# A change to a kernel

A Trainium2 kernel in Tile for eight cores. Each change is traced through the code before it is run; then its result is given, and at the end why.

## The inputs

From the reference program:

~~~python
kernel_name = 'mk_macaron_d1_jaxref_r8_3406a5'
~~~

The reference program's inputs, by name, type and shape, before any split over the cores:

~~~text
L0_attn_x: bfloat16 [4, 512, 128]
L0_attn_Wq: bfloat16 [128, 1024]
L0_attn_Wk: bfloat16 [128, 1024]
L0_attn_Wv: bfloat16 [128, 1024]
L0_attn_Wo: bfloat16 [1024, 128]
L0_ffn_router_w: bfloat16 [128, 8]
L0_ffn_w1: bfloat16 [8, 128, 128]
L0_ffn_w2: bfloat16 [8, 128, 128]
L0_ffn_shared_gate_up: bfloat16 [128, 256]
L0_ffn_shared_down: bfloat16 [128, 128]
L0_ffn_shared_gate_w: bfloat16 [128, 1]
~~~

## The kernel

This version passes the check below.

~~~python
import concourse.bass as bass
import concourse.tile as tile
from concourse import mybir
from concourse.masks import make_identity
F32 = mybir.dt.float32
BF = mybir.dt.bfloat16
H = mybir.dt.float16
ALU = mybir.AluOpType
ACT = mybir.ActivationFunctionType
AX = mybir.AxisListType
BIG = 1.0e30
def input_shard_spec():
    return {"L0_attn_x": (("core_a", "core_b"), None, None)}
def kernel(tc, ins, outs):
    nc = tc.nc
    out = outs[0]
    x_d = ins["L0_attn_x"]
    with (
        tc.tile_pool(name="const", bufs=1) as cp,
        tc.tile_pool(name="work", bufs=2) as wp,
        tc.tile_pool(name="psum", bufs=1, space=bass.MemoryType.PSUM) as pp,
    ):
        pid = nc.partition_id()
        half = pid & 1
        x_sb = cp.tile([128, 4, 128], BF, name="x_sb")
        nc.sync.dma_start(out=x_sb[:], in_=x_d[0].rearrange("(p t) d -> p t d", p=128))
        rw = cp.tile([128, 9], BF, name="rw")
        nc.scalar.dma_start(out=rw[:, 0:8], in_=ins["L0_ffn_router_w"][:, :])
        nc.scalar.dma_start(out=rw[:, 8:9], in_=ins["L0_ffn_shared_gate_w"][:, :])
        w1 = cp.tile([128, 8, 128], BF, name="w1")
        nc.sync.dma_start(out=w1[:], in_=ins["L0_ffn_w1"].rearrange("e d f -> d e f"))
        sgu = cp.tile([128, 256], BF, name="sgu")
        nc.sync.dma_start(out=sgu[:], in_=ins["L0_ffn_shared_gate_up"][:, :])
        w2 = cp.tile([128, 8, 128], BF, name="w2")
        nc.sync.dma_start(out=w2[:], in_=ins["L0_ffn_w2"].rearrange("e f d -> f e d"))
        sd = cp.tile([128, 128], BF, name="sd")
        nc.sync.dma_start(out=sd[:], in_=ins["L0_ffn_shared_down"][:, :])
        wq = cp.tile([128, 1024], BF, name="wq")
        nc.sync.dma_start(out=wq[:], in_=ins["L0_attn_Wq"][:, :])
        wk = cp.tile([128, 1024], BF, name="wk")
        nc.sync.dma_start(out=wk[:], in_=ins["L0_attn_Wk"][:, :])
        wv = cp.tile([128, 1024], BF, name="wv")
        nc.sync.dma_start(out=wv[:], in_=ins["L0_attn_Wv"][:, :])
        wo = cp.tile([128, 8, 128], BF, name="wo")
        nc.sync.dma_start(out=wo[:], in_=ins["L0_attn_Wo"].rearrange("(p r) n -> r p n", r=128))
        nc.scalar.preload_act_table_set("natural_log_exp_and_others")
        ident = cp.tile([128, 128], H, name="ident")
        make_identity(nc, ident[:])
        id2 = cp.tile([128, 64], H, name="id2")
        nc.gpsimd.tensor_copy(id2[0:64, :], ident[0:64, 0:64])
        nc.gpsimd.tensor_copy(id2[64:128, :], ident[64:128, 64:128])
        ind8 = cp.tile([128, 8], H, name="ind8")
        ind8f = cp.tile([128, 8], F32, name="ind8f")
        nc.vector.tensor_reduce(out=ind8f[:], in_=ident[:].rearrange("p (j i) -> p j i", i=16), axis=AX.X, op=ALU.add)
        nc.vector.tensor_copy(ind8[:], ind8f[:])
        indP = cp.tile([128, 64, 16], H, name="indP")
        nc.gpsimd.tensor_copy(indP[:], id2[:].unsqueeze(2).to_broadcast([128, 64, 16]))
        NG = 64
        rst = cp.tile([128, NG], F32, name="rst")
        nc.vector.memset(rst[:], 0.0)
        nc.vector.memset(rst[:].rearrange("p (a j) -> p a j", j=8)[:, :, 0:1], -BIG)
        msk1 = cp.tile([128, NG], F32, name="msk1")
        nc.vector.memset(msk1[:], 1.0)
        nc.vector.memset(msk1[:].rearrange("p (a j) -> p a j", j=8)[:, :, 0:1], 0.0)
        last = {}
        def after(a, b):
            tc.add_manual_dep(a.ins, b.ins.name, mybir.DependencyInfo(mybir.DependencyClass.NoSync, mybir.DependencyReason.DATA), reason="order")
        def load_set(name):
            i = nc.scalar.preload_act_table_set(name)
            if "act" in last:
                after(i, last["act"])
            last["set"] = i
        def act(*a, **k):
            i = nc.scalar.activation(*a, **k)
            if "set" in last:
                after(i, last["set"])
            last["act"] = i
            return i
        def layernorm(xin, T, nm):
            st = wp.tile([128, T, 6], F32, name=f"st_{nm}")
            mv = wp.tile([128, T, 2], F32, name=f"mv_{nm}")
            for t in range(T):
                nc.vector.bn_stats(out=st[:, t, :], in_=xin[:, t, :])
            for t in range(T):
                nc.vector.bn_aggr(out=mv[:, t, :], in_=st[:, t, :])
            rs = wp.tile([128, T], F32, name=f"rs_{nm}")
            ve = wp.tile([128, T], F32, name=f"ve_{nm}")
            nc.vector.tensor_scalar(out=ve[:], in0=mv[:, :, 1], scalar1=1e-5, scalar2=None, op0=ALU.add)
            act(rs[:], ve[:], ACT.Ln)
            act(rs[:], rs[:], ACT.Exp, scale=-0.5)
            if nm != "b":
                load_set("silu_and_others")
            xn = wp.tile([128, T, 128], H, name=f"xn_{nm}")
            for t in range(T):
                nc.vector.tensor_scalar(out=xn[:, t, :], in0=xin[:, t, :], scalar1=mv[:, t, 0:1], scalar2=rs[:, t:t + 1], op0=ALU.subtract, op1=ALU.mult)
            ps = pp.tile([128, T * 128], H, name=f"tp_{nm}", tag="m")
            for t in range(T):
                nc.tensor.transpose(ps[:, t * 128:(t + 1) * 128], xn[:, t, :], ident[:])
            xnT = wp.tile([128, T * 128], H, name=f"xnT_{nm}")
            nc.vector.tensor_copy(xnT[:], ps[:])
            return xnT
        def ffn(xnT, T, nm):
            n = T * 128
            lgp = pp.tile([128, T, 9], F32, name=f"lg_{nm}", tag="m")
            for t in range(T):
                nc.tensor.matmul(lgp[:, t, :], lhsT=xnT[:, t * 128:(t + 1) * 128], rhs=rw[:], start=True, stop=True)
            L = wp.tile([128, T, 9], F32, name=f"L_{nm}")
            nc.vector.tensor_copy(L[:], lgp[:])
            m8 = wp.tile([128, T, 8], F32, name=f"m8_{nm}")
            for t in range(T):
                nc.vector.max(out=m8[:, t, :], in_=L[:, t, 0:8])
            ex = wp.tile([128, T, 8], F32, name=f"ex_{nm}")
            nc.vector.tensor_tensor(out=ex[:], in0=L[:, :, 0:8], in1=m8[:, :, 0:1].to_broadcast([128, T, 8]), op=ALU.subtract)
            th = wp.tile([128, T, 9], F32, name=f"th_{nm}")
            act(th[:, :, 0:8], ex[:], ACT.Tanh, scale=0.5)
            act(th[:, :, 8:9], L[:, :, 8:9], ACT.Tanh, scale=0.5)
            dn = wp.tile([128, T, 8], F32, name=f"dn_{nm}")
            nc.vector.tensor_scalar(out=dn[:], in0=th[:, :, 0:8], scalar1=-1.0, scalar2=1.0, op0=ALU.mult, op1=ALU.add)
            nc.vector.reciprocal(dn[:], dn[:])
            nc.vector.scalar_tensor_tensor(out=ex[:], in0=th[:, :, 0:8], scalar=1.0, in1=dn[:], op0=ALU.add, op1=ALU.mult)
            den = wp.tile([128, T, 1], F32, name=f"den_{nm}")
            nc.vector.tensor_reduce(out=den[:], in_=ex[:], axis=AX.X, op=ALU.add)
            nc.vector.tensor_scalar(out=den[:], in0=den[:], scalar1=2.0, scalar2=None, op0=ALU.mult)
            rec = wp.tile([128, T, 1], F32, name=f"rec_{nm}")
            nc.vector.reciprocal(rec[:], den[:])
            mk = wp.tile([128, T, 8], F32, name=f"mk_{nm}")
            nc.vector.tensor_tensor(out=mk[:], in0=L[:, :, 0:8], in1=m8[:, :, 1:2].to_broadcast([128, T, 8]), op=ALU.is_ge)
            nc.vector.tensor_tensor(out=mk[:], in0=mk[:], in1=rec[:, :, 0:1].to_broadcast([128, T, 8]), op=ALU.mult)
            cw = wp.tile([128, T, 9], H, name=f"cw_{nm}")
            nc.vector.tensor_tensor(out=cw[:, :, 0:8], in0=ex[:], in1=mk[:], op=ALU.mult)
            nc.vector.tensor_scalar(out=cw[:, :, 8:9], in0=th[:, :, 8:9], scalar1=0.25, scalar2=0.25, op0=ALU.mult, op1=ALU.add)
            ec = 1024 // n
            y = pp.tile([128, T, 128], F32, name=f"y_{nm}", tag="o")
            def cbt(es):
                cb = pp.tile([128, len(es), n], H, name=f"cb_{nm}", tag="S", bufs=2)
                for i, e in enumerate(es):
                    for t in range(T):
                        nc.tensor.transpose(cb[:, i, t * 128:(t + 1) * 128], cw[:, t, e:e + 1].to_broadcast([128, 128]), ident[:])
                return cb
            def down(hc, es):
                for i, e in enumerate(es):
                    for t in range(T):
                        nc.tensor.matmul(y[:, t, :], lhsT=hc[:, i, t * 128:(t + 1) * 128], rhs=(w2[:, e, :] if e < 8 else sd[:]), start=(e == 0 and t == 0), stop=(e == 8), skip_group_check=True)
            for e0 in range(0, 8, ec):
                es = list(range(e0, e0 + ec))
                h = pp.tile([128, ec, n], F32, name=f"h_{nm}", tag="ST", bufs=2)
                for i, e in enumerate(es):
                    nc.tensor.matmul(h[:, i, :], lhsT=w1[:, e, :], rhs=xnT[:], start=True, stop=True)
                s = wp.tile([128, ec, n], H, name=f"s_{nm}", bufs=3)
                act(s[:], h[:], ACT.Silu)
                cb = cbt(es)
                hc = wp.tile([128, ec, n], H, name=f"hc_{nm}", bufs=3)
                nc.vector.tensor_tensor(out=hc[:], in0=s[:], in1=cb[:], op=ALU.mult)
                down(hc, es)
            gu = pp.tile([128, 2, n], F32, name=f"gu_{nm}", tag="ST", bufs=2)
            for i in range(2):
                nc.tensor.matmul(gu[:, i, :], lhsT=sgu[:, i * 128:(i + 1) * 128], rhs=xnT[:], start=True, stop=True)
            sg = wp.tile([128, n], H, name=f"sg_{nm}")
            act(sg[:], gu[:, 0, :], ACT.Silu)
            if nm == "a":
                load_set("natural_log_exp_and_others")
            su = wp.tile([128, n], H, name=f"su_{nm}")
            nc.vector.tensor_tensor(out=su[:], in0=sg[:], in1=gu[:, 1, :], op=ALU.mult)
            cb = cbt([8])
            hc = wp.tile([128, 1, n], H, name=f"hcs_{nm}")
            nc.vector.tensor_tensor(out=hc[:], in0=su[:].unsqueeze(1), in1=cb[:], op=ALU.mult)
            down(hc, [8])
            return y
        warm = cp.tile([128, 512], H, name="warm")
        nc.vector.memset(warm[:].bitcast(F32), 0.0)
        wps = pp.tile([128, 512], F32, name="wps", tag="o")
        for _ in range(10):
            nc.tensor.matmul(wps[:], lhsT=warm[:, 0:128], rhs=warm[:], start=True, stop=True)
        xnT = layernorm(x_sb, 4, "a")
        y1 = ffn(xnT, 4, "a")
        x1 = cp.tile([128, 4, 128], F32, name="x1")
        nc.vector.tensor_tensor(out=x1[:], in0=y1[:], in1=x_sb[:], op=ALU.add)
        x2T = layernorm(x1, 4, "b")
        QT = cp.tile([128, 8, 256], H, name="QT")
        KT = cp.tile([128, 8, 512], H, name="KT")
        V = cp.tile([128, 4, 16, 64], H, name="V")
        xq = wp.tile([128, 256], H, name="xq")
        nc.vector.tensor_copy(xq[:], x2T[:, bass.ds(half * 256, 256)])
        x1o = wp.tile([128, 2, 128], F32, name="x1o")
        nc.vector.tensor_copy(x1o[:], x1[:, bass.ds(half * 2, 2), :])
        def projqk(p0):
            q = pp.tile([128, 4, 256], F32, name="pq", tag="ST", bufs=2)
            for i in range(4):
                nc.tensor.matmul(q[:, i, :], lhsT=wq[:, (p0 + i) * 128:(p0 + i + 1) * 128], rhs=xq[:], start=True, stop=True)
            nc.scalar.activation(QT[:, p0:p0 + 4, :], q[:], ACT.Copy, scale=0.125)
            for a in range(2):
                k = pp.tile([128, 2, 512], F32, name="pk", tag="ST", bufs=2)
                for i in range(2):
                    p = p0 + 2 * a + i
                    nc.tensor.matmul(k[:, i, :], lhsT=wk[:, p * 128:(p + 1) * 128], rhs=x2T[:], start=True, stop=True)
                nc.scalar.copy(KT[:, p0 + 2 * a:p0 + 2 * a + 2, :], k[:])
        def projv(kt):
            v = pp.tile([128, 2, 512], F32, name="pv", tag="ST", bufs=2)
            for i in range(2):
                nc.tensor.matmul(v[:, i, :], lhsT=x2T[:, kt * 128:(kt + 1) * 128], rhs=wv[:, i * 512:(i + 1) * 512], start=True, stop=True)
            nc.scalar.copy(V[:, kt, :, :].rearrange("p h d -> p (h d)"), v[:].rearrange("p a b -> p (a b)"))
        projqk(0)
        projqk(4)
        for kt in range(4):
            projv(kt)
        oT = cp.tile([128, 8, 256], H, name="oT")
        gt = [None] * 4
        def stage_a(G):
            bm = wp.tile([128, 2, 2, 2, 8], F32, name="bm", bufs=2)
            for i in range(2):
                p = 2 * G + i
                for par in range(2):
                    for qt in range(2):
                        rows = slice(par * 64, par * 64 + 64)
                        S = pp.tile([128, 512], F32, name="S", tag="S", bufs=2)
                        nc.tensor.matmul(S[:], lhsT=QT[rows, p, qt * 128:(qt + 1) * 128], rhs=KT[rows, p, :], start=True, stop=True)
                        nc.vector.tensor_reduce(out=bm[:, qt, par, i, :], in_=S[:].rearrange("p (t j i) -> p j t i", j=8, i=16), axis=AX.XY, op=ALU.max)
            m = wp.tile([128, NG], F32, name="m", bufs=2)
            nc.vector.tensor_tensor_scan(out=m[:], data0=rst[:], data1=bm[:].rearrange("p a b c d -> p (a b c d)"), initial=-BIG, op0=ALU.add, op1=ALU.max)
            gn = wp.tile([128, 2, 2, 8, 8], H, name="gn", bufs=2)
            nc.gpsimd.memset(gn[:], 0.0)
            gsl = gn[:, :, :, 2 * G:2 * G + 2, :]
            m4 = m[:].rearrange("p (a b c d) -> p a b c d", a=2, b=2, c=2)
            for a in range(2):
                nc.vector.tensor_scalar(out=gsl[:, a], in0=m4[:, a], scalar1=-1.0, scalar2=None, op0=ALU.mult)
            d1 = wp.tile([128, NG], F32, name="d1", bufs=2)
            d2 = wp.tile([128, NG], F32, name="d2", bufs=2)
            nc.gpsimd.memset(d1[:], 0.0)
            nc.gpsimd.memset(d2[:], -BIG)
            d14 = d1[:].rearrange("p (a b c d) -> p a b c d", a=2, b=2, c=2)
            d24 = d2[:].rearrange("p (a b c d) -> p a b c d", a=2, b=2, c=2)
            for a in range(2):
                nc.gpsimd.tensor_tensor(out=d14[:, a, :, :, 1:8], in0=m4[:, a, :, :, 0:7], in1=gsl[:, a, :, :, 1:8], op=ALU.add)
                nc.gpsimd.tensor_tensor(out=d24[:, a, :, :, 1:8], in0=gsl[:, a, :, :, 1:8], in1=gsl[:, a, :, :, 0:7], op=ALU.subtract)
            al = wp.tile([128, NG], F32, name="al", bufs=2)
            act(al[:], d2[:], ACT.Exp)
            gp = pp.tile([128, 256], H, name="gp", tag="m")
            for qt in range(2):
                nc.tensor.transpose(gp[:, qt * 128:(qt + 1) * 128], gn[:, qt].rearrange("p b c d -> p (b c d)"), ident[:])
            gT = wp.tile([128, 256], H, name="gT", bufs=2)
            nc.vector.tensor_copy(gT[:], gp[:])
            gt[G] = (gT, d1, al)
        def stage_b(G):
            gT, d1, al = gt[G]
            PTs = []
            rp = pp.tile([128, 2, 2, 2, 8], F32, name="rp", tag="m")
            for i in range(2):
                p = 2 * G + i
                PT = wp.tile([128, 2, 4, 256], H, name="PT", bufs=4)
                for kk in range(2):
                    st = pp.tile([128, 2, 2, 256], F32, name="st", tag="ST", bufs=2)
                    for k1 in range(2):
                        kt = 2 * kk + k1
                        for par in range(2):
                            rows = slice(par * 64, par * 64 + 64)
                            nc.tensor.matmul(st[:, par, k1, :], lhsT=KT[rows, p, kt * 128:(kt + 1) * 128], rhs=QT[rows, p, :], start=True, stop=False)
                        for par in range(2):
                            rows = slice(par * 64, par * 64 + 64)
                            nc.tensor.matmul(st[:, par, k1, :], lhsT=indP[rows, 8 * p:8 * p + 8, :].rearrange("p j i -> p (j i)"), rhs=gT[rows, :], start=False, stop=True)
                    act(PT[:, :, 2 * kk:2 * kk + 2, :], st[:], ACT.Exp)
                for par in range(2):
                    for qt in range(2):
                        for kt in range(4):
                            nc.tensor.matmul(rp[:, qt, par, i, :], lhsT=PT[:, par, kt, qt * 128:(qt + 1) * 128], rhs=ind8[:], start=(kt == 0), stop=(kt == 3))
                PTs.append(PT)
            l = wp.tile([128, NG], F32, name="l", bufs=2)
            nc.vector.tensor_tensor_scan(out=l[:], data0=al[:], data1=rp[:].rearrange("p a b c d -> p (a b c d)"), initial=0.0, op0=ALU.mult, op1=ALU.add)
            ln = wp.tile([128, NG], F32, name="ln", bufs=2)
            act(ln[:], l[:], ACT.Ln)
            e = wp.tile([128, NG], F32, name="e", bufs=2)
            nc.gpsimd.tensor_tensor(out=e[:], in0=d1[:], in1=ln[:], op=ALU.subtract)
            C = wp.tile([128, NG], F32, name="C", bufs=2)
            nc.vector.tensor_tensor_scan(out=C[:], data0=msk1[:], data1=e[:], initial=0.0, op0=ALU.mult, op1=ALU.add)
            lw = wp.tile([128, NG // 8, 8], F32, name="lw", bufs=2)
            C3 = C[:].rearrange("p (a j) -> p a j", j=8)
            nc.gpsimd.tensor_tensor(out=lw[:], in0=C3[:, :, 7:8].to_broadcast([128, NG // 8, 8]), in1=C3, op=ALU.subtract)
            nc.gpsimd.tensor_tensor(out=lw[:], in0=lw[:], in1=ln[:].rearrange("p (a j) -> p a j", j=8), op=ALU.subtract)
            w = wp.tile([128, 2, 2, 2, 8], H, name="w", bufs=2)
            act(w[:].rearrange("p a b c d -> p (a b c d)"), lw[:].rearrange("p a j -> p (a j)"), ACT.Exp)
            w16 = wp.tile([128, 2, 2, 2, 128], H, name="w16", bufs=2)
            nc.gpsimd.tensor_copy(w16[:].rearrange("p a b c (j i) -> p (a b c j) i", i=16), w[:].rearrange("p a b c d -> p (a b c d)").unsqueeze(2).to_broadcast([128, NG, 16]))
            W = pp.tile([128, 2, 2, 256], H, name="W", tag="m")
            for i in range(2):
                for par in range(2):
                    for qt in range(2):
                        nc.tensor.transpose(W[:, i, par, qt * 128:(qt + 1) * 128], w16[:, qt, par, i, :], ident[:])
            for i in range(2):
                p = 2 * G + i
                PT = PTs[i]
                for par in range(2):
                    nc.vector.tensor_tensor(out=PT[:, par], in0=PT[:, par], in1=W[:, i, par, :].unsqueeze(1).to_broadcast([128, 4, 256]), op=ALU.mult)
                op = pp.tile([128, 256], F32, name="op", tag="o")
                for kt in range(4):
                    for par in range(2):
                        h = 2 * p + par
                        nc.tensor.matmul(op[par * 64:par * 64 + 64, :], lhsT=V[:, kt, h, :], rhs=PT[:, par, kt, :], start=(kt == 0), stop=(kt == 3))
                nc.scalar.copy(oT[:, p, :], op[:])
        stage_a(0)
        for G in range(4):
            if G < 3:
                stage_a(G + 1)
            stage_b(G)
        ap = pp.tile([128, 2, 128], F32, name="ap", tag="o")
        for qt in range(2):
            for p in range(8):
                nc.tensor.matmul(ap[:, qt, :], lhsT=oT[:, p, qt * 128:(qt + 1) * 128], rhs=wo[:, p, :], start=(p == 0), stop=(p == 7))
        x2 = cp.tile([128, 2, 128], F32, name="x2")
        nc.vector.tensor_tensor(out=x2[:], in0=ap[:], in1=x1o[:], op=ALU.add)
        x3T = layernorm(x2, 2, "c")
        y3 = ffn(x3T, 2, "c")
        mine = cp.tile([128, 2, 128], BF, name="mine")
        nc.vector.tensor_tensor(out=mine[:], in0=y3[:], in1=x2[:], op=ALU.add)
        every = cp.tile([128, 8, 256], BF, name="every")
        with tc.collective(replica_groups=[list(range(8))], shared_outs=[every[:]], sems=1) as cc:
            (recv,) = cc.sems
            inc = cc.remote_dma_broadcast_einops(every[:], mine[:].rearrange("p t d -> p (t d)"), remote_sem=recv, repeat="R p f -> S p R f")
            cc.wait_inc(recv, 16, acquire=[every[:]])
        nc.sync.dma_start(
            out=out.rearrange("b (p h t) d -> p b h (t d)", p=128, h=2),
            in_=every[:].rearrange("p (b h) f -> p b h f", h=2),
        )
~~~

## The check

Each version is built for the chip and then run in the instruction-level simulator with its race detector on. The run must end, and the outputs must be finite and agree with the reference within bounds. A version can fail by a data race, a semaphore race, a deadlock, NaN or inf, wrong values, a read of memory that it has not written, or a refusal by the build. The simulator fills memory that was never written with NaN and refuses most reads of bytes that still belong to an earlier tile. Tile gives a tile its slot at its first write; tiles of one tag take their slots in the order in which the code first writes them, while other ready work may be reordered; a deadlock over slots is found when the kernel is built.

## Change 1, to the kernel above

~~~diff
--- before.py
+++ after.py
@@ -46,22 +46,31 @@
         nc.scalar.preload_act_table_set("natural_log_exp_and_others")
         ident = cp.tile([128, 128], H, name="ident")
         make_identity(nc, ident[:])
-        id2 = cp.tile([128, 64], H, name="id2")
-        nc.gpsimd.tensor_copy(id2[0:64, :], ident[0:64, 0:64])
-        nc.gpsimd.tensor_copy(id2[64:128, :], ident[64:128, 64:128])
         ind8 = cp.tile([128, 8], H, name="ind8")
         ind8f = cp.tile([128, 8], F32, name="ind8f")
         nc.vector.tensor_reduce(out=ind8f[:], in_=ident[:].rearrange("p (j i) -> p j i", i=16), axis=AX.X, op=ALU.add)
         nc.vector.tensor_copy(ind8[:], ind8f[:])
-        indP = cp.tile([128, 64, 16], H, name="indP")
-        nc.gpsimd.tensor_copy(indP[:], id2[:].unsqueeze(2).to_broadcast([128, 64, 16]))
-        NG = 64
+        indP = cp.tile([128, 8, 16], H, name="indP")
+        nc.gpsimd.memset(indP[:], 0.0)
+        for r0 in (0, 64):
+            nc.gpsimd.tensor_copy(indP[r0:r0 + 8], ident[r0:r0 + 8, r0:r0 + 8].unsqueeze(2).to_broadcast([8, 8, 16]))
+        NG = 32
         rst = cp.tile([128, NG], F32, name="rst")
         nc.vector.memset(rst[:], 0.0)
         nc.vector.memset(rst[:].rearrange("p (a j) -> p a j", j=8)[:, :, 0:1], -BIG)
-        msk1 = cp.tile([128, NG], F32, name="msk1")
-        nc.vector.memset(msk1[:], 1.0)
-        nc.vector.memset(msk1[:].rearrange("p (a j) -> p a j", j=8)[:, :, 0:1], 0.0)
+        gns, dds, abs_ = [], [], []
+        for k in range(2):
+            gn = cp.tile([128, 2, 2, 64], H, name=f"gn{k}")
+            nc.gpsimd.memset(gn[:], 0.0)
+            gns.append(gn)
+            dd = cp.tile([128, 2, 4, 8], F32, name=f"dd{k}")
+            nc.gpsimd.memset(dd[:], -BIG)
+            dds.append(dd)
+        for k in range(3):
+            ab = cp.tile([128, 3, 4, 8], F32, name=f"ab{k}")
+            nc.gpsimd.memset(ab[:], 0.0)
+            nc.gpsimd.memset(ab[:, 2, :, 7:8], 1.0)
+            abs_.append(ab)
         last = {}
         def after(a, b):
             tc.add_manual_dep(a.ins, b.ins.name, mybir.DependencyInfo(mybir.DependencyClass.NoSync, mybir.DependencyReason.DATA), reason="order")
@@ -183,127 +192,154 @@
         nc.vector.tensor_copy(xq[:], x2T[:, bass.ds(half * 256, 256)])
         x1o = wp.tile([128, 2, 128], F32, name="x1o")
         nc.vector.tensor_copy(x1o[:], x1[:, bass.ds(half * 2, 2), :])
-        def projqk(p0):
-            q = pp.tile([128, 4, 256], F32, name="pq", tag="ST", bufs=2)
-            for i in range(4):
+        def projq(p0, n):
+            q = pp.tile([128, n, 256], F32, name="pq", tag="ST", bufs=2)
+            for i in range(n):
                 nc.tensor.matmul(q[:, i, :], lhsT=wq[:, (p0 + i) * 128:(p0 + i + 1) * 128], rhs=xq[:], start=True, stop=True)
-            nc.scalar.activation(QT[:, p0:p0 + 4, :], q[:], ACT.Copy, scale=0.125)
-            for a in range(2):
-                k = pp.tile([128, 2, 512], F32, name="pk", tag="ST", bufs=2)
-                for i in range(2):
-                    p = p0 + 2 * a + i
-                    nc.tensor.matmul(k[:, i, :], lhsT=wk[:, p * 128:(p + 1) * 128], rhs=x2T[:], start=True, stop=True)
-                nc.scalar.copy(KT[:, p0 + 2 * a:p0 + 2 * a + 2, :], k[:])
+            nc.scalar.activation(QT[:, p0:p0 + n, :], q[:], ACT.Copy, scale=0.125)
+        def projk(p0, n, eng):
+            k = pp.tile([128, n, 512], F32, name="pk", tag="ST", bufs=2)
+            for i in range(n):
+                nc.tensor.matmul(k[:, i, :], lhsT=wk[:, (p0 + i) * 128:(p0 + i + 1) * 128], rhs=x2T[:], start=True, stop=True)
+            eng(KT[:, p0:p0 + n, :], k[:])
         def projv(kt):
             v = pp.tile([128, 2, 512], F32, name="pv", tag="ST", bufs=2)
             for i in range(2):
                 nc.tensor.matmul(v[:, i, :], lhsT=x2T[:, kt * 128:(kt + 1) * 128], rhs=wv[:, i * 512:(i + 1) * 512], start=True, stop=True)
             nc.scalar.copy(V[:, kt, :, :].rearrange("p h d -> p (h d)"), v[:].rearrange("p a b -> p (a b)"))
-        projqk(0)
-        projqk(4)
-        for kt in range(4):
-            projv(kt)
         oT = cp.tile([128, 8, 256], H, name="oT")
-        gt = [None] * 4
-        def stage_a(G):
-            bm = wp.tile([128, 2, 2, 2, 8], F32, name="bm", bufs=2)
-            for i in range(2):
-                p = 2 * G + i
+        St, bmt, mt, gTt, PTt, rpt, lt, czt, Wt = {}, {}, {}, {}, {}, {}, {}, {}, {}
+        def S(p, k):
+            qt, par = divmod(k, 2)
+            rows = slice(par * 64, par * 64 + 64)
+            St[p, k] = pp.tile([128, 512], F32, name="S", tag="S", bufs=2)
+            nc.tensor.matmul(St[p, k][:], lhsT=QT[rows, p, qt * 128:(qt + 1) * 128], rhs=KT[rows, p, :], start=True, stop=True)
+        def red(p, k):
+            if k == 0:
+                bmt[p] = wp.tile([128, 4, 8], F32, name="bm", bufs=2)
+            nc.vector.tensor_reduce(out=bmt[p][:, k, :], in_=St[p, k][:].rearrange("p (t j i) -> p j t i", j=8, i=16), axis=AX.XY, op=ALU.max)
+        def maxes(p):
+            m = wp.tile([128, NG], F32, name="m", bufs=2)
+            nc.vector.tensor_tensor_scan(out=m[:], data0=rst[:], data1=bmt[p][:].rearrange("p a j -> p (a j)"), initial=-BIG, op0=ALU.add, op1=ALU.max)
+            g = gns[p % 2][:].rearrange("p a b s -> p (a b) s")[:, :, 0:8]
+            m3 = m[:].rearrange("p (a j) -> p a j", j=8)
+            nc.vector.tensor_scalar(out=g, in0=m3, scalar1=-1.0, scalar2=None, op0=ALU.mult)
+            dd = dds[p % 2]
+            nc.gpsimd.tensor_tensor(out=dd[:, 0, :, 1:8], in0=g[:, :, 1:8], in1=g[:, :, 0:7], op=ALU.subtract)
+            nc.gpsimd.tensor_tensor(out=dd[:, 1, :, 0:7], in0=m3[:, :, 0:7], in1=g[:, :, 1:8], op=ALU.add)
+        def gtr(p):
+            gp = pp.tile([128, 2, 128], H, name="gp", tag="m")
+            for qt in range(2):
+                nc.tensor.transpose(gp[:, qt, :], gns[p % 2][:, qt].rearrange("p b s -> p (b s)"), ident[:])
+            gTt[p] = wp.tile([128, 256], H, name="gT", bufs=2)
+            nc.scalar.copy(gTt[p][:], gp[:].rearrange("p a b -> p (a b)"))
+            act(abs_[p % 3][:, 0:2], dds[p % 2][:], ACT.Exp)
+        def prob(p, kk):
+            if kk == 0:
+                PTt[p] = wp.tile([128, 2, 4, 256], H, name="PT", bufs=4)
+            st = pp.tile([128, 2, 2, 256], F32, name="st", tag="ST", bufs=2)
+            for k1 in range(2):
+                kt = 2 * kk + k1
                 for par in range(2):
-                    for qt in range(2):
-                        rows = slice(par * 64, par * 64 + 64)
-                        S = pp.tile([128, 512], F32, name="S", tag="S", bufs=2)
-                        nc.tensor.matmul(S[:], lhsT=QT[rows, p, qt * 128:(qt + 1) * 128], rhs=KT[rows, p, :], start=True, stop=True)
-                        nc.vector.tensor_reduce(out=bm[:, qt, par, i, :], in_=S[:].rearrange("p (t j i) -> p j t i", j=8, i=16), axis=AX.XY, op=ALU.max)
-            m = wp.tile([128, NG], F32, name="m", bufs=2)
-            nc.vector.tensor_tensor_scan(out=m[:], data0=rst[:], data1=bm[:].rearrange("p a b c d -> p (a b c d)"), initial=-BIG, op0=ALU.add, op1=ALU.max)
-            gn = wp.tile([128, 2, 2, 8, 8], H, name="gn", bufs=2)
-            nc.gpsimd.memset(gn[:], 0.0)
-            gsl = gn[:, :, :, 2 * G:2 * G + 2, :]
-            m4 = m[:].rearrange("p (a b c d) -> p a b c d", a=2, b=2, c=2)
-            for a in range(2):
-                nc.vector.tensor_scalar(out=gsl[:, a], in0=m4[:, a], scalar1=-1.0, scalar2=None, op0=ALU.mult)
-            d1 = wp.tile([128, NG], F32, name="d1", bufs=2)
-            d2 = wp.tile([128, NG], F32, name="d2", bufs=2)
-            nc.gpsimd.memset(d1[:], 0.0)
-            nc.gpsimd.memset(d2[:], -BIG)
-            d14 = d1[:].rearrange("p (a b c d) -> p a b c d", a=2, b=2, c=2)
-            d24 = d2[:].rearrange("p (a b c d) -> p a b c d", a=2, b=2, c=2)
-            for a in range(2):
-                nc.gpsimd.tensor_tensor(out=d14[:, a, :, :, 1:8], in0=m4[:, a, :, :, 0:7], in1=gsl[:, a, :, :, 1:8], op=ALU.add)
-                nc.gpsimd.tensor_tensor(out=d24[:, a, :, :, 1:8], in0=gsl[:, a, :, :, 1:8], in1=gsl[:, a, :, :, 0:7], op=ALU.subtract)
-            al = wp.tile([128, NG], F32, name="al", bufs=2)
-            act(al[:], d2[:], ACT.Exp)
-            gp = pp.tile([128, 256], H, name="gp", tag="m")
+                    rows = slice(par * 64, par * 64 + 64)
+                    nc.tensor.matmul(st[:, par, k1, :], lhsT=KT[rows, p, kt * 128:(kt + 1) * 128], rhs=QT[rows, p, :], start=True, stop=False)
+                for par in range(2):
+                    rows = slice(par * 64, par * 64 + 64)
+                    nc.tensor.matmul(st[:, par, k1, :], lhsT=indP[rows].rearrange("p j i -> p (j i)"), rhs=gTt[p][rows, :], start=False, stop=True)
+            act(PTt[p][:, :, 2 * kk:2 * kk + 2, :], st[:], ACT.Exp)
+        def rsum(p, kk):
+            if kk == 0:
+                rpt[p] = pp.tile([128, 4, 8], F32, name="rp", tag="o")
+            for c in range(4):
+                qt, par = divmod(c, 2)
+                for kt in (2 * kk, 2 * kk + 1):
+                    nc.tensor.matmul(rpt[p][:, c, :], lhsT=PTt[p][:, par, kt, qt * 128:(qt + 1) * 128], rhs=ind8[:], start=(kt == 0 and c == 0), stop=(kt == 3), skip_group_check=True)
+        def lscan(p):
+            l = wp.tile([128, NG], F32, name="l", bufs=2)
+            ab = abs_[p % 3]
+            nc.vector.tensor_tensor_scan(out=l[:], data0=ab[:, 0].rearrange("p a j -> p (a j)"), data1=rpt[p][:].rearrange("p a j -> p (a j)"), initial=0.0, op0=ALU.mult, op1=ALU.add)
+            cz = wp.tile([128, 2, NG], F32, name="cz", bufs=2)
+            nc.gpsimd.tensor_tensor(out=cz[:], in0=ab[:, 1:3].rearrange("p k a j -> p k (a j)"), in1=l[:].unsqueeze(1).to_broadcast([128, 2, NG]), op=ALU.divide)
+            czt[p] = cz
+        def wscan(p):
+            w = wp.tile([128, NG], H, name="w", bufs=2)
+            cz = czt[p]
+            nc.vector.tensor_tensor_scan(out=w[:, ::-1], data0=cz[:, 0, ::-1], data1=cz[:, 1, ::-1], initial=0.0, op0=ALU.mult, op1=ALU.add)
+            w16 = wp.tile([128, 4, 128], H, name="w16", bufs=2)
+            nc.gpsimd.tensor_copy(w16[:].rearrange("p a (j i) -> p (a j) i", i=16), w[:].unsqueeze(2).to_broadcast([128, NG, 16]))
+            czt[p] = w16
+        def wtr(p):
+            Wt[p] = pp.tile([128, 2, 256], H, name="W", tag="m")
+            for c in range(4):
+                qt, par = divmod(c, 2)
+                nc.tensor.transpose(Wt[p][:, par, qt * 128:(qt + 1) * 128], czt[p][:, c, :], ident[:])
+        def wmul(p, par):
+            PT = PTt[p]
+            nc.vector.tensor_tensor(out=PT[:, par], in0=PT[:, par], in1=Wt[p][:, par, :].unsqueeze(1).to_broadcast([128, 4, 256]), op=ALU.mult)
+        def pv(p):
+            o = pp.tile([128, 256], F32, name="op", tag="o")
+            for kt in range(4):
+                for par in range(2):
+                    nc.tensor.matmul(o[par * 64:par * 64 + 64, :], lhsT=V[:, kt, 2 * p + par, :], rhs=PTt[p][:, par, kt, :], start=(kt == 0), stop=(kt == 3))
+            nc.scalar.copy(oT[:, p, :], o[:])
+        NP = 8
+        extra = {
+            0: [lambda: projk(1, 1, nc.scalar.copy), lambda: projk(2, 2, nc.scalar.copy), lambda: projq(2, 2)],
+            1: [lambda: projv(0), lambda: projv(1)],
+            2: [lambda: projv(2), lambda: projv(3), lambda: projk(4, 2, nc.scalar.copy)],
+            3: [lambda: projq(4, 4)],
+            4: [lambda: projk(6, 2, nc.scalar.copy)],
+        }
+        projq(0, 2)
+        projk(0, 1, nc.vector.tensor_copy)
+        S(0, 0)
+        S(0, 1)
+        ap = None
+        for t in range(NP + 3):
+            A, B, C, D = t < NP, 0 <= t - 1 < NP, 0 <= t - 2 < NP, 0 <= t - 3 < NP
+            ex = extra.get(t, [])
+            if B:
+                gtr(t - 1)
+                prob(t - 1, 0)
+                prob(t - 1, 1)
+            if A:
+                red(t, 0)
+                S(t, 2)
+            if C:
+                wscan(t - 2)
+            if A:
+                red(t, 1)
+                S(t, 3)
+            if D:
+                pv(t - 3)
+            if C:
+                wtr(t - 2)
+            for f in ex:
+                f()
+            if A:
+                red(t, 2)
+            if C:
+                wmul(t - 2, 0)
+            if B:
+                rsum(t - 1, 0)
+            if t + 1 < NP:
+                S(t + 1, 0)
+            if A:
+                red(t, 3)
+            if B:
+                rsum(t - 1, 1)
+            if C:
+                wmul(t - 2, 1)
+            if t + 1 < NP:
+                S(t + 1, 1)
+            if A:
+                maxes(t)
+            if B:
+                lscan(t - 1)
+        ap = pp.tile([128, 2, 128], F32, name="ap", tag="S", bufs=2)
+        for p in range(8):
             for qt in range(2):
-                nc.tensor.transpose(gp[:, qt * 128:(qt + 1) * 128], gn[:, qt].rearrange("p b c d -> p (b c d)"), ident[:])
-            gT = wp.tile([128, 256], H, name="gT", bufs=2)
-            nc.vector.tensor_copy(gT[:], gp[:])
-            gt[G] = (gT, d1, al)
-        def stage_b(G):
-            gT, d1, al = gt[G]
-            PTs = []
-            rp = pp.tile([128, 2, 2, 2, 8], F32, name="rp", tag="m")
-            for i in range(2):
-                p = 2 * G + i
-                PT = wp.tile([128, 2, 4, 256], H, name="PT", bufs=4)
-                for kk in range(2):
-                    st = pp.tile([128, 2, 2, 256], F32, name="st", tag="ST", bufs=2)
-                    for k1 in range(2):
-                        kt = 2 * kk + k1
-                        for par in range(2):
-                            rows = slice(par * 64, par * 64 + 64)
-                            nc.tensor.matmul(st[:, par, k1, :], lhsT=KT[rows, p, kt * 128:(kt + 1) * 128], rhs=QT[rows, p, :], start=True, stop=False)
-                        for par in range(2):
-                            rows = slice(par * 64, par * 64 + 64)
-                            nc.tensor.matmul(st[:, par, k1, :], lhsT=indP[rows, 8 * p:8 * p + 8, :].rearrange("p j i -> p (j i)"), rhs=gT[rows, :], start=False, stop=True)
-                    act(PT[:, :, 2 * kk:2 * kk + 2, :], st[:], ACT.Exp)
-                for par in range(2):
-                    for qt in range(2):
-                        for kt in range(4):
-                            nc.tensor.matmul(rp[:, qt, par, i, :], lhsT=PT[:, par, kt, qt * 128:(qt + 1) * 128], rhs=ind8[:], start=(kt == 0), stop=(kt == 3))
-                PTs.append(PT)
-            l = wp.tile([128, NG], F32, name="l", bufs=2)
-            nc.vector.tensor_tensor_scan(out=l[:], data0=al[:], data1=rp[:].rearrange("p a b c d -> p (a b c d)"), initial=0.0, op0=ALU.mult, op1=ALU.add)
-            ln = wp.tile([128, NG], F32, name="ln", bufs=2)
-            act(ln[:], l[:], ACT.Ln)
-            e = wp.tile([128, NG], F32, name="e", bufs=2)
-            nc.gpsimd.tensor_tensor(out=e[:], in0=d1[:], in1=ln[:], op=ALU.subtract)
-            C = wp.tile([128, NG], F32, name="C", bufs=2)
-            nc.vector.tensor_tensor_scan(out=C[:], data0=msk1[:], data1=e[:], initial=0.0, op0=ALU.mult, op1=ALU.add)
-            lw = wp.tile([128, NG // 8, 8], F32, name="lw", bufs=2)
-            C3 = C[:].rearrange("p (a j) -> p a j", j=8)
-            nc.gpsimd.tensor_tensor(out=lw[:], in0=C3[:, :, 7:8].to_broadcast([128, NG // 8, 8]), in1=C3, op=ALU.subtract)
-            nc.gpsimd.tensor_tensor(out=lw[:], in0=lw[:], in1=ln[:].rearrange("p (a j) -> p a j", j=8), op=ALU.subtract)
-            w = wp.tile([128, 2, 2, 2, 8], H, name="w", bufs=2)
-            act(w[:].rearrange("p a b c d -> p (a b c d)"), lw[:].rearrange("p a j -> p (a j)"), ACT.Exp)
-            w16 = wp.tile([128, 2, 2, 2, 128], H, name="w16", bufs=2)
-            nc.gpsimd.tensor_copy(w16[:].rearrange("p a b c (j i) -> p (a b c j) i", i=16), w[:].rearrange("p a b c d -> p (a b c d)").unsqueeze(2).to_broadcast([128, NG, 16]))
-            W = pp.tile([128, 2, 2, 256], H, name="W", tag="m")
-            for i in range(2):
-                for par in range(2):
-                    for qt in range(2):
-                        nc.tensor.transpose(W[:, i, par, qt * 128:(qt + 1) * 128], w16[:, qt, par, i, :], ident[:])
-            for i in range(2):
-                p = 2 * G + i
-                PT = PTs[i]
-                for par in range(2):
-                    nc.vector.tensor_tensor(out=PT[:, par], in0=PT[:, par], in1=W[:, i, par, :].unsqueeze(1).to_broadcast([128, 4, 256]), op=ALU.mult)
-                op = pp.tile([128, 256], F32, name="op", tag="o")
-                for kt in range(4):
-                    for par in range(2):
-                        h = 2 * p + par
-                        nc.tensor.matmul(op[par * 64:par * 64 + 64, :], lhsT=V[:, kt, h, :], rhs=PT[:, par, kt, :], start=(kt == 0), stop=(kt == 3))
-                nc.scalar.copy(oT[:, p, :], op[:])
-        stage_a(0)
-        for G in range(4):
-            if G < 3:
-                stage_a(G + 1)
-            stage_b(G)
-        ap = pp.tile([128, 2, 128], F32, name="ap", tag="o")
-        for qt in range(2):
-            for p in range(8):
-                nc.tensor.matmul(ap[:, qt, :], lhsT=oT[:, p, qt * 128:(qt + 1) * 128], rhs=wo[:, p, :], start=(p == 0), stop=(p == 7))
+                nc.tensor.matmul(ap[:, qt, :], lhsT=oT[:, p, qt * 128:(qt + 1) * 128], rhs=wo[:, p, :], start=(p == 0 and qt == 0), stop=(p == 7), skip_group_check=True)
         x2 = cp.tile([128, 2, 128], F32, name="x2")
         nc.vector.tensor_tensor(out=x2[:], in0=ap[:], in1=x1o[:], op=ALU.add)
         x3T = layernorm(x2, 2, "c")
~~~

### Trace

1. The hunks, in order.
   - Constants: `id2` and `msk1` go. `indP` shrinks to [128,8,16]. `NG` becomes 32. Rings `gns` (2), `dds` (2) and `abs_` (3) are added in `cp`.
   - Projections: `projqk` becomes `projq` and `projk`, on tag `ST`.
   - Attention: stages become per-pair functions on tags `S`, `m`, `o`, `ST`, in an 11-trip software pipeline (`range(NP + 3)`).
   - Weights: the log-space path becomes `ALU.divide` and a reversed scan.
   - Output: `ap` moves to tag `S`, with a single `start` on its first matmul.

2. PSUM space. Tag `m` holds at most 1 KiB of `tp`, `gp` or `W`, plus the small `lg`: one bank. Tag `S` has two slots of 2 KiB: two banks. Tag `ST` has two slots of 4 KiB: four banks. Tag `o` is one bank. The total is eight of eight, and no new tile enlarges a slot.

3. `indP`. The memset covers all of it, then rows 0..7 and 64..71 receive identity blocks from `ident[r0:r0 + 8, r0:r0 + 8]`, which `make_identity` wrote. Does `gT` put its maxima on those rows? `gns` is [128,2,2,64] and `maxes` writes only columns `[:, :, 0:8]`. The transpose of "p (b s)" puts par b, block j on partition 64b+j. With `indP[rows]`, key j*16+i receives row j of `gT`. The other 56 rows are zero on both sides. The bias is therefore the same as before.

4. Rings and names. `gn0` and `gn1` carry different `name=` strings, as do the `dd` and `ab` tiles. Would a tag taken from the Python variable make them share one slot? `ffn` assigns `hc` twice, under names `hc_` with bufs=3 and `hcs_` with the default, which fits tags by name. Reuse: `maxes(t)` writes ring t%2, and `gtr(t)` reads it on trip t+1, before `maxes(t+2)` on trip t+2. Tile also tracks the write-after-read.

5. Projection order.
   - Before the loop: `projq(0, 2)` and `projk(0, 1)` feed `S(0, 0)` and `S(0, 1)`.
   - t=0: the extras write KT 1..3 and QT 2..3 before `S(1, 0)`.
   - t=2: KT 4..5 is written. t=3: `projq(4, 4)` runs before `S(4, 0)`.
   - t=4: KT 6..7 is written before `S(6, 0)` on t=5.
   - V is complete after t=2, and `pv(0)` first reads it on t=3.
   No read comes ahead of its writer.

6. Tag `S`, two slots. The order is S(t,0), S(t,1), red(t,0), S(t,2), red(t,1), S(t,3), red(t,2), S(t+1,0), red(t,3), S(t+1,1). Every new write follows the reduce of the tile two earlier. On the last trips `ap` follows red(7,2), and `x2` reads it before the `cb` tiles of the last ffn.

7. Tags `o` and `m`, one slot each. On trip t=4, `pv(1)` writes `op` after `lscan(2)` on trip 3 released `rp(2)`. Its copy releases `op`, then `rsum(3, 0)` writes `rp(3)`, and `lscan(3)` ends it. On t=10 only `pv(7)` remains. Tag `m` alternates `gp(t-1)`, read by the copy in `gtr`, and `W(t-2)`, read by two `wmul` calls before the next trip's `gp`. `pv(t-3)` needs `wmul(t-3)` from trip t-1. Could a tile wait on a later one of its own tag? Each reader stands before the next allocation in code, so no cycle forms.

8. Written bits of `rp`. The first matmul has `start=(kt == 0 and c == 0)`. The Trainium skill's PSUM page states that such a matmul clears bits over the whole 2 KiB bank on the quadrants written, and that later ones overwrite where the bit is clear. Here M is 128, so all quadrants are cleared. c=0 kt=1 adds; c=1, 2, 3 with kt=0 overwrite their own eight columns, then add. `rsum(p, 1)` adds kt 2 and 3. No other tile holds the bank between the two calls. `ap` uses the same idiom: p=0 qt=0 clears, p=0 qt=1 overwrites. MATMULs complete in program order per the skill, and the group operands become ready together per half.

9. Row tiles into one bank. In `st`, par selects the 2 KiB bank, so rows 0..63 and 64..127 write different banks. Each S tile has one par. The k1=1 start clears bits of a bank whose k1=0 half is already complete, so nothing is lost.

10. `PT` has four bufs. PT(p) is born on trip p+1 and last read by `pv` on p+3, so at most three are live. `rsum` reads precede `wmul` in code, and the tracked write-after-read holds them. `cz` lives from p+1 to p+2 with two bufs; `w16` lives within one trip.

11. Algebra. The old weight is w_j = (1/l_j)·∏_{k>j} exp(m_{k-1}−m_k)/l_k. The new recursion is w_j = (exp(m_j−m_{j+1})/l_j)·w_{j+1}, with w_7 = 1/l_7. `dd[:, 1, :, 0:7]` is m_j + g_{j+1}; column 7 stays -BIG, so its Exp is 0 and the reversed scan resets between groups. `ab[:, 2]` is 1 only at column 7. `dd[:, 0]` column 0 stays -BIG, resetting the `l` scan. The order c = 2·qt+par agrees in `bm`, `gns`, `rp`, `w16` and `W`.

12. Finiteness. Can l be zero? Block 0 holds its own maximum, so l_0 is about 1 or more, and each later block either holds the running maximum or carries l forward by alpha near 1. The divide stays finite. Small w underflows to zero in fp16, as the old fp16 `w` did.

13. Operand legality. GpSimd touches only SBUF. VectorE scans take at most one PSUM input (`rp`). `gT` is copied from PSUM by ScalarE, which may read 2-byte data. The reversed views `w[:, ::-1]` are step −1 along the free dimension, and the skill's Vector page admits step ±1. Whether the builder's slicing takes it, whether a scan may write fp16, and whether GpSimd has `divide` are not shown by the printed lines.

14. Activation sets. Exp calls in `gtr` and `prob` go through `act` after the set loaded at the end of the first ffn. Copies use a function present in every set. The silu load of layernorm "c" is ordered after the last act.

15. Weighing. No order, slot, bit or index fault appeared. The riskiest new access is the shared-bank accumulation in `rsum`, closed by the single `start` on c=0 kt=0 together with the one-slot tag `o`. The remaining doubt is a build refusal over the reversed fp16 scan or the GpSimd divide. The forecast is that the version passes.

Verdict before the run: it passes the check (chance of passing: 77 in 100).

### Result

The version was refused by the build.

~~~text
AssertionError: tensor_tensor on nc.gpsimd: divide with in0 dt.float32, in1 dt.float32 and out dt.float32 has no Pool-engine datapath: with a floating-point out the Pool engine runs only pow, or add, subtract and mult on floating-point inputs (neuron-cc: NCC_IBIR766 "the Pool engine only supports pow/add/subtract/mult for float TensorTensor", or NCC_IXCG966 / NCC_IXCG083 when in0 is a 32- or 64-bit integer); use nc.vector.tensor_tensor
~~~

## Trying a fix

The message refuses an `ALU.divide` issued as `nc.gpsimd.tensor_tensor` with in0, in1 and out all float32: for a floating-point output the Pool engine runs only pow, add, subtract and mult. The one such line is in `lscan`, where change 1 writes `cz` as `ab[:, 1:3]` over the broadcast `l`; `abs_`, `l` and `cz` are all F32 tiles. Steps 13 and 15 left this operation as a doubt. The repair must supply the same quotient on an engine that has divide, and the message names `nc.vector.tensor_tensor`. Moving the instruction keeps the weight recursion and its rounding to one division. The other GpSimd `tensor_tensor` calls, both in `maxes`, use subtract and add on floating-point operands, so they need no change.

~~~diff
--- before.py
+++ after.py
@@ -260,5 +260,5 @@
             nc.vector.tensor_tensor_scan(out=l[:], data0=ab[:, 0].rearrange("p a j -> p (a j)"), data1=rpt[p][:].rearrange("p a j -> p (a j)"), initial=0.0, op0=ALU.mult, op1=ALU.add)
             cz = wp.tile([128, 2, NG], F32, name="cz", bufs=2)
-            nc.gpsimd.tensor_tensor(out=cz[:], in0=ab[:, 1:3].rearrange("p k a j -> p k (a j)"), in1=l[:].unsqueeze(1).to_broadcast([128, 2, NG]), op=ALU.divide)
+            nc.vector.tensor_tensor(out=cz[:], in0=ab[:, 1:3].rearrange("p k a j -> p k (a j)"), in1=l[:].unsqueeze(1).to_broadcast([128, 2, NG]), op=ALU.divide)
             czt[p] = cz
         def wscan(p):
~~~

VectorE is the engine that the message offers for this divide, and all operands are SBUF tiles starting at partition 0. The scan that writes `l` and the later scan that reads `cz` are on the same engine, with Tile tracking both dependences; no tile or slot is added. The refusal may have hidden a second one, over the reversed `::-1` views or the float16 scan output in `wscan`. That doubt is smaller than the chance of a pass. Chance of passing: 77 in 100.

The patched version stopped with an error in the simulator.

~~~text
concourse.bass_interp.WorkerFailure: Worker process crashed during simulation: 1 (exit code 1), 2 (exit code 1), 3 (exit code 1), 4 (exit code 1), 5 (exit code 1), 6 (exit code 1), 7 (exit code 1), 8 (exit code 1)
Worker 1 raised NotImplementedError: DVE TensorTensor wait:S[DVE_88]>=76 out=[dt.float32@cz_503_set:[[64, 128], [1, 64]]] in=[dt.float32@ab0_156_set+32:[[96, 128], [1, 64]], dt.float32@l_501_set:[[32, 128], [0, 2], [1, 32]]] op=AluOpType.divide  update:S[DVE_88]++1 layer=timed_kernel: divide has no VectorE implementation on trn2 (neuron-cc rejects it); use GpSimd
(The other workers' errors are in this exception's `raised`, and on stderr.)
~~~

### A second try, on top of the first

The run shows that the first try's patch fell short: its cause was right that Pool has no float divide, but the engine chosen has none either. The build now passes, and the simulator stops at the VectorE TensorTensor whose out is `cz`, whose inputs are `ab0` at offset 32 and `l`, and whose op is divide, with "no VectorE implementation on trn2". Its pointer to GpSimd leads back to the first refusal, since all three operands are float32. So the fault is the operation that change 1 put into `lscan`, on either engine. A repair has to supply ab/l without a tensor-tensor divide. The kernel already uses `nc.vector.reciprocal` in place on `dn`, and float32 mult is allowed on Pool. Inverting `l` once serves both planes of `cz`, and `l` has no other reader.

~~~diff
--- before.py
+++ after.py
@@ -260,5 +260,6 @@
             nc.vector.tensor_tensor_scan(out=l[:], data0=ab[:, 0].rearrange("p a j -> p (a j)"), data1=rpt[p][:].rearrange("p a j -> p (a j)"), initial=0.0, op0=ALU.mult, op1=ALU.add)
             cz = wp.tile([128, 2, NG], F32, name="cz", bufs=2)
-            nc.vector.tensor_tensor(out=cz[:], in0=ab[:, 1:3].rearrange("p k a j -> p k (a j)"), in1=l[:].unsqueeze(1).to_broadcast([128, 2, NG]), op=ALU.divide)
+            nc.vector.reciprocal(l[:], l[:])
+            nc.gpsimd.tensor_tensor(out=cz[:], in0=ab[:, 1:3].rearrange("p k a j -> p k (a j)"), in1=l[:].unsqueeze(1).to_broadcast([128, 2, NG]), op=ALU.mult)
             czt[p] = cz
         def wscan(p):
~~~

Both operations are ones that the messages or the passing kernel admit, and Tile orders scan, reciprocal, product and `wscan`. Since `l` stays near 1 or above, the reciprocal is finite, and the extra rounding in float32 is far below that of the float16 `w`. The build has now taken the reversed views and the float16 scan output, so what remains is a simulator fault or a value error later in the pipeline. That risk is modest. Chance of passing: 85 in 100.

The patched version passed the check.

The run confirms that a VectorE `reciprocal` followed by a float32 `ALU.mult` on GpSimd is accepted and gives values within bounds; the patched version was not run on a chip. It cures the fault: the refused operation is gone. It gives up the single rounding of a division and adds one VectorE instruction per pair. The product could also stand on `nc.vector`, which was not run, or the weights could be formed in logs, as before the change.

## Why change 1 failed

The first rule is the builder's, and comes from its message: it is a test of engine, operation and dtype, so no schedule or data value matters. The kernel before the change kept within it, because each of its GpSimd `tensor_tensor` calls was an add or a subtract, and the weights were formed through `ACT.Ln` and `ACT.Exp`.

The first try uncovered a second rule: in the simulator for trn2, a VectorE `tensor_tensor` has no divide either. The builder's advice to use `nc.vector.tensor_tensor` therefore does not help with this operation. For float32 operands, a quotient of two tensors can be built from `reciprocal` and a multiply, as in the patch that passed, or through logs, as in the kernel before the change.

On a chip. The build refuses this version, so no program exists and nothing reaches a chip.

The trace in hindsight. Step 13 went wrong. It named the exact doubt, "whether GpSimd has `divide`", and left it as "not shown by the printed lines"; step 15 then kept it as a remaining doubt under a forecast of a pass. The printed code did give a warning: in the passing kernel every `nc.gpsimd.tensor_tensor` uses `ALU.add` or `ALU.subtract`, so the divide was a new operation for that call. It also takes its reciprocals with `nc.vector.reciprocal` and then multiplies, as `ffn` does with `rec`. These are hints, not the rules, which the messages state.

Step 13 also cited the Vector page's step ±1 for reversed views. That is a condition of a fast mode, not of legality. The patched version keeps `w[:, ::-1]` as the float16 output of the scan and passes, so that half of step 15's doubt was unfounded.

Step 12's divide was never run. The patched version passes with the reciprocal of the same `l`, which agrees with its argument that `l` is never zero. Step 7's slot orders hold on recount, as do step 2's eight banks and step 11's algebra.

To carry over. When a change puts an arithmetic operation on an engine that the passing kernel never ran there, check that operation and its dtypes against what the engine supports, and check the engine that a message proposes too: on trn2 a float32 `tensor_tensor` divide is refused on GpSimd and has no VectorE implementation, while `reciprocal` and a multiply pass.
